# A change to a kernel

A Trainium2 kernel in raw Bass. Each change is traced through the code before it is run; then its result is given, and at the end why.

## The inputs

From the reference program:

~~~python
kernel_name = 'mk_prb_d1_jaxref_r8_d7edf2'
_drawn_inputs = setup_inputs
def setup_inputs(seed: int=0):
    np.random.seed(seed)
    _w = jnp.asarray
    def _L0_attn_setup():
        import jax, jax.numpy as jnp
        import numpy as np
        B, S, E, H = (2, 256, 256, 16)
        D = E // H
        NEG = -1e+30
        def alibi_slopes(n_heads):
            return jnp.asarray(2.0 ** (-8.0 * np.arange(1, n_heads + 1) / n_heads), dtype=jnp.float32)
        key = jax.random.key(seed)
        ks = jax.random.split(key, 5)
        sc = 0.02
        return {'x': jax.random.normal(ks[0], (B, S, E), dtype=jnp.float32), 'Wq': jax.random.normal(ks[1], (E, E), dtype=jnp.float32) * sc, 'Wk': jax.random.normal(ks[2], (E, E), dtype=jnp.float32) * sc, 'Wv': jax.random.normal(ks[3], (E, E), dtype=jnp.float32) * sc, 'Wo': jax.random.normal(ks[4], (E, E), dtype=jnp.float32) * sc, 'bo': jnp.zeros((E,), dtype=jnp.float32)}
    _L0_attn_in = _L0_attn_setup()
    def _L0_ffn_setup():
        import jax, jax.numpy as jnp
        import numpy as np
        TOP_K = 2
        key = jax.random.key(seed)
        ks = jax.random.split(key, 4)
        G, S, F, E, H = (4, 256, 256, 8, 256)
        return {'x': jax.random.normal(ks[0], (G, S, F), dtype=jnp.float32), 'router_logits': jax.random.normal(ks[1], (F, E), dtype=jnp.float32) * 0.02, 'gating_einsum': jax.random.normal(ks[2], (E, 2, H, F), dtype=jnp.float32) * 0.02, 'linear': jax.random.normal(ks[3], (E, H, F), dtype=jnp.float32) * 0.02, 'per_expert_scale': jnp.ones((E,), dtype=jnp.float32), 'router_scale': jnp.ones((F,), dtype=jnp.float32)}
    _L0_ffn_in = _L0_ffn_setup()
    _d = {'L0_attn_x': _L0_attn_in['x'], 'L0_attn_Wq': _L0_attn_in['Wq'], 'L0_attn_Wk': _L0_attn_in['Wk'], 'L0_attn_Wv': _L0_attn_in['Wv'], 'L0_attn_Wo': _L0_attn_in['Wo'], 'L0_attn_bo': _L0_attn_in['bo'], 'L0_ffn_router_logits': _L0_ffn_in['router_logits'], 'L0_ffn_gating_einsum': _L0_ffn_in['gating_einsum'], 'L0_ffn_linear': _L0_ffn_in['linear'], 'L0_ffn_per_expert_scale': _L0_ffn_in['per_expert_scale'], 'L0_ffn_router_scale': _L0_ffn_in['router_scale']}
    _x0 = _d['L0_attn_x']
    _d['L0_attn_x'] = jax.random.normal(jax.random.fold_in(jax.random.key(seed), 1), (4, 1024, 256), dtype=_x0.dtype)
    del _x0
    return _d
def setup_inputs(seed=0):
    import zlib
    import numpy as np
    out = dict(_drawn_inputs(seed))
    spreads = {'L0_attn_bo': (0.0, 0.1),
     'L0_ffn_per_expert_scale': (1.0, 0.6),
     'L0_ffn_router_scale': (1.0, 0.6)}
    factors = {'L0_attn_Wq': 8.0,
     'L0_attn_Wk': 8.0,
     'L0_attn_Wv': 3.573,
     'L0_attn_Wo': 3.581,
     'L0_ffn_router_logits': 5.078,
     'L0_ffn_gating_einsum': 4.379,
     'L0_ffn_linear': 4.382}
    for name, (base, spread) in spreads.items():
        noise = np.random.default_rng([zlib.crc32(name.encode()), seed]).standard_normal(out[name].shape)
        drawn = base * np.exp(spread * noise) if base else spread * noise
        out[name] = jnp.asarray(drawn.astype(out[name].dtype))
    for name, factor in factors.items():
        out[name] = (out[name] * factor).astype(out[name].dtype)
    return out
~~~

## The kernel

This version passes the check below. Parts that the changes do not touch are left out, as marked.

~~~python
from contextlib import ExitStack
import concourse.bass as bass
from concourse import mybir
import numpy as np
P = 128
F32 = mybir.dt.float32
BF16 = mybir.dt.bfloat16
I32 = mybir.dt.int32
U32 = mybir.dt.uint32
U16 = mybir.dt.uint16
ALU = mybir.AluOpType
ACT = mybir.ActivationFunctionType
AX_X = mybir.AxisListType.X
ds = bass.ds
B, S, D = 4, 1024, 256
NH, HD = 16, 16
TOK = B * S
NT = TOK // P
DH = D // P
NQ = NH // 4
NE, HID = 8, 256
CH = 512
NC = TOK // CH
NST = 2 * TOK // P + NE
LN_EPS, RMS_EPS = 1e-5, 1e-6
NEG = -1e30
KT = S // P
Q_PART = [0, 1, 2, 0, 1, 0]
K_PART = [0, 0, 0, 1, 1, 2]
R_ALIBI = 6 * HD
R_MAX = R_ALIBI + 6
ROWS = R_MAX + 3
VW = HD + 1
SCALE = float(HD) ** -0.5
UNITS = [
    [(0, 0, 0, 512)],
    [(0, 0, 512, 512)],
    [(0, 1, 128, 384), (384, 3, 384, 128)],
    [(0, 1, 512, 512)],
    [(0, 2, 256, 256), (256, 6, 768, 256)],
    [(0, 2, 512, 512)],
    [(0, 3, 512, 512)],
    [(0, 4, 512, 512)],
    [(0, 5, 640, 384), (384, 7, 896, 128)],
]
NU = len(UNITS)
DIAG = [[c for c, kt, q0, _ in u if q0 == kt * P] for u in UNITS]
MASKED = [sum(map(len, DIAG[:u])) for u in range(NU + 1)]
def pv_halves(unit):
    diagonal = [(c, kt, q0, P) for c, kt, q0, _ in unit if q0 == kt * P]
    if diagonal:
        return [(c + P, kt, q0 + P, w - P) for c, kt, q0, w in unit if w > P], diagonal
    (c, kt, q0, w), = unit
    return [(c, kt, q0, w // 2)], [(c + w // 2, kt, q0 + w // 2, w // 2)]
PV = [pv_halves(u) for u in UNITS]
PRING = 3
ITEMS = [(h, qt) for h in range(4) for qt in (7, 0, 1, 6, 5, 2, 3, 4)]
NI = len(ITEMS) + 1
LEAD = 12
SLOTS = 4 * NU
FIRST_PART = 24
def slot_items():
    ahead1 = [(1, k) for k in range(LEAD, NI)]
    ahead2 = [(2, k) for k in range(LEAD)]
    out, done = [], 0
    for s in range(SLOTS):
        if s < FIRST_PART:
            upto = (s + 1) * len(ahead1) // FIRST_PART
            out.append(ahead1[done:upto])
            done = upto
        else:
            n = s - FIRST_PART
            out.append(ahead2[n:n + 1])
    return out
SLOT_ITEMS = slot_items()
assert sum(map(len, SLOT_ITEMS)) == NI
def head_buffers(nc, ctx):
    sb = lambda name, shape, dt=F32: ctx.enter_context(nc.sbuf_tensor(name, shape, dt))
    sem = lambda name: ctx.enter_context(nc.semaphore(name))
    return {
        "qs": [sb(f"qs{i}", [ROWS, 4, S], BF16) for i in range(NQ)],
        "ks": [sb(f"ks{i}", [ROWS, 4, S], BF16) for i in range(NQ)],
        "vs": [sb(f"vs{i}", [P, KT, 4, VW]) for i in range(NQ)],
        "stack_in": [sem(f"stack_in{i}") for i in range(NQ)],
        "v_in": [sem(f"v_in{i}") for i in range(NQ)],
        "const_in": sem("const_in"),
    }
STACK_DMAS = 2 * len(Q_PART)
def load_quad(sp, scratch, heads, b, hq):
    parts_of = scratch["qk"][hq]
    for r in range(len(Q_PART)):
        for side, dst, part in ((0, heads["qs"][hq], Q_PART[r]), (1, heads["ks"][hq], K_PART[r])):
            src = parts_of[part, 4 * HD * side:4 * HD * (side + 1), ds(S * b, S)]
            sp.dma_start(dst[HD * r:HD * (r + 1), :, :], src.rearrange("(h d) t -> d h t", d=HD)).then_inc(heads["stack_in"][hq], 16)
    sp.dma_start(heads["vs"][hq][:, :, :, :].rearrange("p t h w -> p t (h w)"),
                 scratch["v"][hq][ds(S * b, S), :].rearrange("(t p) w -> p t w", p=P)).then_inc(heads["v_in"][hq], 16)
def project(nc, ins, scratch, keep):
    with ExitStack() as ctx:
        sb = lambda name, shape, dt=F32: ctx.enter_context(nc.sbuf_tensor(name, shape, dt))
        ps = lambda name, shape: ctx.enter_context(nc.psum_tensor(name, shape, F32))
        sem = lambda name: ctx.enter_context(nc.semaphore(name))
# ... lines 102 to 147 left out
        RING = 2
        def chunks(eng, body):
# ... lines 150 to 153 left out
            body(NC - 1, 1, False, NC // 2 - 1)
        x_rows = ins["x"].rearrange("(c t p) d -> c p t d", c=NC, p=P)
        xn_rows = scratch["xn"].rearrange("(c t p) d -> c p t d", c=NC, p=P)
        @block.sync
        def _(sp):
# ... lines 159 to 162 left out
            for q in range(NQ):
                sp.sem_inc(parts_stored[q], 16)
            sp.dma_start(w_vr[:, :, 0:D], ins["w_v"]).then_inc(weights_in, 16)
            sp.dma_start(w_vr[:, :, D:D + NE], ins["w_r"]).then_inc(weights_in, 16)
            sp.dma_start(rscale[:, :], ins["router_scale"]).then_inc(weights_in, 16)
            sp.dma_start(w_qk[:, :, :, :], ins["w_qk"]).then_inc(weights_in, 16)
            def stores(c, par, load):
                sp.wait_ge(xn_ready, c + 1)
# ... lines 171 to 173 left out
                for q in range(NQ):
                    sp.wait_ge(p3_ready, 4 * c + q + 1 + RING)
                    sp.dma_start(scratch["qk"][q].rearrange("a p t -> p a t")[:, :, ds(CH * c, CH)],
                                 parts[:, q]).then_inc(parts_stored[q], 16)
                sp.wait_ge(v_taken, 4 * c + 4 + RING)
                for q in range(NQ):
                    sp.dma_start(scratch["v"][q].rearrange("(t p) w -> p t w", p=P)[:, ds(4 * c, 4), :],
                                 vt[:, par, :, q].rearrange("p t h w -> p t (h w)")).then_inc(v_stored[par], 16)
            with sp.Fori(0, NC // 2 - 1) as i:
                stores(2 * i, 0, True)
                stores(2 * i + 1, 1, True)
            sp.wait_ge(unused_set, 2)
            sp.dma_start(scratch["map"].rearrange("(s p) c -> p s c", p=P), unused[:, :, :]).then_inc(map_stored, 16)
            stores(NC - 2, 0, False)
            stores(NC - 1, 1, False)
# ... lines 189 to 195 left out
        def _(pool):
# ... lines 197 to 204 left out
            STEPS = 3
# ... lines 206 to 219 left out
            def body(c, par, nxt, i):
                if nxt:
                    rstds(c + 1, 1 - par)
                for q in range(NQ):
                    pool.wait_ge(p2_ready, 4 * c + q + 1)
                    pool.tensor_tensor(parts[:, q, 2], rest[:, q % 2], parts[:, q, 1], ALU.subtract).then_inc(p3_ready, 1)
# ... lines 226 to 255 left out
            def body(c, par, nxt, i):
                if nxt:
                    normalise(c + 1, 1 - par, i + par)
                for q in range(NQ):
                    n = 4 * c + q
                    dve.wait_ge(p1_ready, n + 1)
                    dve.wait_ge(p3_ready, n + 1)
                    dve.tensor_tensor(rest[:, q % 2], qkpsum[:, q % 2], parts[:, q, 0], ALU.subtract).then_inc(rest_ready, 1)
                    dve.wait_ge(rest_ready, n + 1 + RING)
                    dve.tensor_copy(parts[:, q, 1], rest[:, q % 2]).then_inc(p2_ready, 1)
                if nxt:
                    evacuate(c + 1, 1 - par)
            chunks(dve, body)
        @block.scalar
        def _(act):
            act.sem_inc(v_taken, RING)
            def evacuate(c, par):
                act.wait_ge(tp_ready, 2 * c + 1)
                act.activation(xT[:, par, 0], tpsum[:, 0], ACT.Copy).then_inc(xT0_ready, 1)
            evacuate(0, 0)
            act.wait_ge(ones_set, 1)
            def body(c, par, nxt, i):
                for q in range(NQ):
                    n = 4 * c + q
                    act.wait_ge(qk_ready, n + 1)
                    act.wait_ge(parts_stored[q], 16 * (c + 1))
                    act.activation(parts[:, q, 0], qkpsum[:, q % 2], ACT.Copy).then_inc(p1_ready, 1)
                if nxt:
                    evacuate(c + 1, 1 - par)
                act.wait_ge(v_stored[par], 16 * NQ * (i + 1))
                for t in range(4):
                    act.wait_ge(v_ready, 4 * c + t + 1)
                    act.activation(vt[:, par, t].rearrange("p q h w -> p (q h) w")[:, :, 0:HD],
                                   vpsum[:, t % 2, 0:D].rearrange("p (g w) -> p g w", w=HD), ACT.Copy)
                    act.activation(keep["logits"][:, ds(4 * c + t, 1), :].rearrange("p a e -> p (a e)"),
                                   vpsum[:, t % 2, D:D + NE], ACT.Copy).then_inc(v_taken, 1)
            chunks(act, body)
# ... lines 293 to 304 left out
            def body(c, par, nxt, i):
                pe.wait_ge(xT0_ready, c + 1)
                pe.wait_ge(xT1_ready, c + 1)
                for q in range(NQ):
                    pe.wait_ge(rest_ready, 4 * c + q + 1)
                    for dh in range(DH):
                        last = pe.matmul(qkpsum[:, q % 2], w_qk[:, dh, q], xT[:, par, dh], start=dh == 0, stop=dh == DH - 1)
                    last.then_inc(qk_ready, 1)
                if nxt:
                    transposes(c + 1, 1 - par)
                for t in range(4):
                    pe.wait_ge(v_taken, 4 * c + t + 1)
                    for dh in range(DH):
                        last = pe.matmul(vpsum[:, t % 2, 0:D + NE], xT[:, par, dh, t * P:(t + 1) * P], w_vr[:, dh],
                                         start=dh == 0, stop=dh == DH - 1)
                    last.then_inc(v_ready, 1)
            chunks(pe, body)
def route(nc, ins, scratch, keep, heads):
    with ExitStack() as ctx:
        sb = lambda name, shape, dt=F32: ctx.enter_context(nc.sbuf_tensor(name, shape, dt))
        sem = lambda name: ctx.enter_context(nc.semaphore(name))
        counts = ctx.enter_context(nc.psum_tensor("counts", [P, 2, CH], F32))
# ... lines 327 to 352 left out
        scale_in = sem("scale_in")
        pool_set = sem("pool_set")
        rms_ready = sem("rms_ready")
        pool_step = sem("pool_step_r")
# ... lines 357 to 365 left out
        def _(sp):
            sp.dma_start(escale[:, :], ins["expert_scale"].partition_broadcast(P)).then_inc(scale_in, 16)
            sp.wait_ge(scale_in, 16)
            load_quad(sp, scratch, heads, 0, 0)
            for q in range(NQ):
                sp.dma_start(heads["qs"][q][R_ALIBI:R_MAX, :, :], ins["c_q"][q]).then_inc(heads["const_in"], 16)
                sp.dma_start(heads["ks"][q][R_ALIBI:ROWS, :, :], ins["c_k"]).then_inc(heads["const_in"], 16)
            for hq in range(1, 3):
                load_quad(sp, scratch, heads, 0, hq)
        @block.gpsimd
        def _(pool):
            pool.tensor_scalar(msqe[:, :], keep["msq"][:, :], RMS_EPS, None, ALU.add).then_inc(pool_step, 1)
            pool.wait_ge(pool_step, 1)
            pool.tensor_tensor(rms[:, :], msqe[:, :], keep["mhalf"][:, 0:NT], ALU.pow).then_inc(rms_ready, 1)
            pool.iota(rank_of[:, :], pattern=[[-1, NE]], base=NE, channel_multiplier=0, allow_small_or_imprecise_dtypes=True).then_inc(pool_set, 1)
            pool.iota(tile_no[:, :, :], pattern=[[1, NST], [0, NE]], base=0, channel_multiplier=0, allow_small_or_imprecise_dtypes=True).then_inc(pool_set, 1)
            pool.memset(reset[:, :, :], 1.0).then_inc(pool_step, 1)
            pool.memset(ones[:, :], 1.0).then_inc(pool_set, 1)
            pool.wait_ge(pool_step, 2)
            pool.memset(reset[:, :, 0:1], 0.0).then_inc(pool_set, 1)
            pool.wait_ge(pool_set, 4)
            pool.affine_select(out=tri[:, :], in_=ones[:, :], compare_op=ALU.is_gt, fill=0.0,
                               base=0, pattern=[[1, P]], channel_multiplier=-1).then_inc(pool_set, 1)
            for k in range(2):
                for c in range(2):
                    pool.iota(keep["entries"][:, k, :, c], pattern=[[P, NT]], base=k * c * TOK, channel_multiplier=1).then_inc(pool_set, 1)
            mask = keep["mask"]
            pool.memset(mask[:, :], 0.0).then_inc(pool_step, 1)
            pool.wait_ge(pool_step, 3)
            pool.affine_select(out=mask[:, :], in_=mask[:, :], compare_op=ALU.is_ge, fill=NEG,
                               base=S - P, pattern=[[-1, S]], channel_multiplier=1).then_inc(pool_set, 1)
        @block.tensor
        def _(pe):
            pe.wait_ge(pool_set, 5)
            pe.wait_ge(both_ready, 1)
            rhs = both[:, :, :].rearrange("p t e -> p (t e)")
            pe.matmul(counts[:, 0, 0:NT * NE], tri[:, :], rhs, start=True, stop=True)
            pe.matmul(counts[:, 1, 0:NT * NE], ones[:, :], rhs, start=True, stop=True).then_inc(counted, 1)
        @block.scalar
        def _(act):
            act.wait_ge(shifted, 1)
            act.activation(expd[:, :, :], expd[:, :, :], ACT.Exp).then_inc(exp_ready, 1)
        @block.vector
        def _(dve):
            steps = [0]
            def then(ins_):
                ins_.then_inc(dve_step, 1)
                steps[0] += 1
                dve.wait_ge(dve_step, steps[0])
            dve.wait_ge(rms_ready, 1)
            dve.wait_ge(pool_set, 10)
            dve.wait_ge(scale_in, 16)
            then(dve.tensor_scalar(rms[:, :], rms[:, :], float(D) ** -0.5, None, ALU.mult))
            then(dve.tensor_tensor(logit[:, :, :], keep["logits"][:, :, :], per_expert(rms[:, :]), ALU.mult))
            src = logit
            rank3 = rank_of[:, :].rearrange("p (a e) -> p a e", a=1).to_broadcast(E3)
            for k in range(2):
                then(dve.tensor_reduce(top[k][:, :], src[:, :, :], AX_X, ALU.max))
                then(dve.tensor_tensor(hit[:, :, :], src[:, :, :], per_expert(top[k][:, :]), ALU.is_equal))
                then(dve.tensor_tensor(key[:, :, :], hit[:, :, :], rank3, ALU.mult))
                then(dve.tensor_reduce(first[:, :], key[:, :, :], AX_X, ALU.max))
                then(dve.tensor_tensor(chosen[k][:, :, :], rank3, per_expert(first[:, :]), ALU.is_equal))
                if k == 0:
                    then(dve.scalar_tensor_tensor(masked[:, :, :].rearrange("p t e -> p (t e)"),
                                                  chosen[0][:, :, :].rearrange("p t e -> p (t e)"), NEG,
                                                  logit[:, :, :].rearrange("p t e -> p (t e)"), ALU.mult, ALU.add))
                    src = masked
            dve.tensor_tensor(expd[:, :, :], logit[:, :, :], per_expert(top[0][:, :]), ALU.subtract).then_inc(shifted, 1)
            dve.tensor_tensor(both[:, :, :], chosen[0][:, :, :], chosen[1][:, :, :], ALU.add).then_inc(both_ready, 1)
            dve.wait_ge(exp_ready, 1)
            then(dve.tensor_reduce(esum[:, :], expd[:, :, :], AX_X, ALU.add))
            then(dve.reciprocal(esum[:, :], esum[:, :]))
            then(dve.tensor_tensor(prob[:, :, :], expd[:, :, :], per_expert(esum[:, :]), ALU.mult))
            for k in range(2):
                then(dve.tensor_tensor(picked[:, :, :], prob[:, :, :], chosen[k][:, :, :], ALU.mult))
                then(dve.tensor_reduce(pk[k][:, :], picked[:, :, :], AX_X, ALU.add))
            then(dve.tensor_tensor(renorm[:, :], pk[0][:, :], pk[1][:, :], ALU.add))
            then(dve.tensor_scalar(guard[:, :], renorm[:, :], 0.0, None, ALU.is_le))
            then(dve.tensor_tensor(renorm[:, :], renorm[:, :], guard[:, :], ALU.add))
            then(dve.reciprocal(renorm[:, :], renorm[:, :]))
            scale3 = escale[:, :].rearrange("p (a e) -> p a e", a=1).to_broadcast(E3)
            for k in range(2):
                then(dve.tensor_tensor(picked[:, :, :], scale3, chosen[k][:, :, :], ALU.mult))
                then(dve.tensor_reduce(sk[:, :], picked[:, :, :], AX_X, ALU.add))
                then(dve.tensor_tensor(sk[:, :], sk[:, :], renorm[:, :], ALU.mult))
                then(dve.tensor_tensor(keep["weight"][:, k], sk[:, :], pk[k][:, :], ALU.mult))
            dve.wait_ge(counted, 1)
            view = lambda j: counts[:, j, 0:NT * NE].rearrange("p (t e) -> p e t", e=NE)
            then(dve.tensor_copy(cnt[:, :, :], view(1)))
            flat = lambda a: a[:, :, :].rearrange("p e t -> p (e t)")
            then(dve.tensor_tensor_scan(flat(run), flat(reset), flat(cnt), 0.0, ALU.mult, ALU.add))
            then(dve.tensor_scalar(total[:, :], run[:, :, NT - 1], float(P - 1), None, ALU.add))
            then(dve.tensor_copy(total_i[:, :], total[:, :]))
            then(dve.tensor_scalar(tiles_i[:, :], total_i[:, :], P.bit_length() - 1, None, ALU.arith_shift_right))
            then(dve.tensor_copy(tiles[:, :], tiles_i[:, :]))
            then(dve.tensor_tensor_scan(ends[:, :], reset[:, 0, 1:NE + 1], tiles[:, :], 0.0, ALU.mult, ALU.add))
            then(dve.tensor_tensor(base[:, :], ends[:, :], tiles[:, :], ALU.subtract))
            then(dve.tensor_scalar(base[:, :], base[:, :], float(P), None, ALU.mult))
            then(dve.tensor_tensor(pos[:, :, :], run[:, :, :], cnt[:, :, :], ALU.subtract))
            then(dve.tensor_tensor(pos[:, :, :], pos[:, :, :], view(0), ALU.add))
            then(dve.tensor_tensor(pos[:, :, :], pos[:, :, :], base[:, :].rearrange("p (e a) -> p e a", a=1).to_broadcast([P, NE, NT]), ALU.add))
            for k in range(2):
                then(dve.tensor_tensor(picked[:, :, :], pos[:, :, :].rearrange("p e t -> p t e"), chosen[k][:, :, :], ALU.mult))
                then(dve.tensor_reduce(slot_f[:, :], picked[:, :, :], AX_X, ALU.add))
                then(dve.tensor_copy(keep["slot"][:, k], slot_f[:, :]))
            then(dve.tensor_tensor(past[:, :, :], tile_no[:, :, :], ends[0:1, :].rearrange("p (a e) -> p a e", a=1).to_broadcast([1, NST, NE]), ALU.is_ge))
            then(dve.tensor_reduce(tile_f[:, :], past[:, :, :], AX_X, ALU.add))
            dve.tensor_scalar(keep["tile_expert"][:, :], tile_f[:, :], float(NE - 1), None, ALU.min).then_inc(routed, 1)
            dve.wait_ge(routed, 1)
def attend(nc, ins, scratch, keep, heads):
    with ExitStack() as ctx:
        sb = lambda name, shape, dt=F32: ctx.enter_context(nc.sbuf_tensor(name, shape, dt))
        sem = lambda name: ctx.enter_context(nc.semaphore(name))
        qs, ks, vs = heads["qs"], heads["ks"], heads["vs"]
        probs = sb("probs", [P, PRING, 4, CH])
        junk = sb("junk", [P, 2, S], BF16)
        maxima = sb("maxima", [P, 2, 4, KT])
        mrest = sb("mrest", [4 * KT, P])
        mparts = sb("mparts", [4 * KT, 2, 3, P], BF16)
        entries = sb("entries_now", [P, 2, 2, 2, 2], I32)
        slots = sb("slots", [P, 2, 2, 2], I32)
        mpsum = ctx.enter_context(nc.psum_tensor("mpsum", [P, 2, S], F32))
        spsum = ctx.enter_context(nc.psum_tensor("spsum", [P, 2, CH], F32))
        cpsum = ctx.enter_context(nc.psum_tensor("cpsum", [P, 2, CH], F32))
        stack_in, const_in, v_in = heads["stack_in"], heads["const_in"], heads["v_in"]
        mrow_in = [sem(f"mrow_in{i}") for i in range(NQ)]
        cleared = sem("cleared")
        passed = sem("passed3")
        m_ready = sem("m_ready")
        m_taken = sem("m_taken")
        max_step = sem("max_step")
        max_split = sem("max_split")
        s_ready = sem("s_ready")
        exp_done = sem("exp_done")
        masked = sem("masked")
        pv_done = sem("pv_done")
        ctx_taken = sem("ctx_taken")
        entries_in = [sem(f"entries_in{i}") for i in range(2)]
        entries_out = [sem(f"entries_out{i}") for i in range(2)]
        block = ctx.enter_context(nc.Block())
        RING = 2
# ... lines 507 to 509 left out
        def steps(eng, body):
            with eng.Fori(0, B - 1) as b:
                for hq in range(NQ):
                    body(NQ * b + hq, b, hq, lambda j: True)
            for hq in range(NQ):
                body(NQ * (B - 1) + hq, B - 1, hq, lambda j, hq=hq: hq + j < NQ)
# ... lines 516 to 518 left out
        def _(sp):
            def maxima_rows(n, hq):
                sp.wait_ge(max_split, n + 1)
                for j in range(3):
                    sp.dma_start(qs[hq][R_MAX + j:R_MAX + j + 1, :, :], mparts[:, hq % 2, j, :]).then_inc(mrow_in[hq], 16)
            def tile_entries(t, par):
                sp.dma_start(entries[:, par], keep["entries"][:, :, ds(2 * t, 2), :]).then_inc(entries_in[par], 16)
# ... lines 526 to 529 left out
            for e in range(NE):
                sp.dma_start(keep["w_gu"][:, e * DH:(e + 1) * DH], ins["w_gu"][:, e * DH:(e + 1) * DH]).then_inc(keep["w_gu_in"], 16)
            def body(t, b, hq, has):
                par = hq % 2
                if has(3):
                    sp.wait_ge(pv_done, PRING + NU * t)
                    load_quad(sp, scratch, heads, *quad(b, hq, 3))
                if has(1):
                    maxima_rows(t + 1, (hq + 1) % NQ)
                sp.wait_ge(entries_out[par], 64 * (2 * b + hq // 2 + 1))
                if has(2):
                    tile_entries(t + 2, par)
# ... lines 542 to 545 left out
        def _(pool):
            def body(t, b, hq, has):
                par = hq % 2
                wait_apart(pool, entries_in[par], 32 * (2 * b + hq // 2 + 1))
                for i in range(2):
                    for k in range(2):
                        pool.indirect_dma_start(scratch["map"], bass.IndirectOffsetOnAxis(ap=slots[:, par, k, i:i + 1].bitcast(U32), axis=0),
                                                entries[:, par, k, i, :], None).then_inc(entries_out[par], 16)
                for j in range(1, NU + 1):
                    if j == NU and not has(1):
                        continue
                    mask_unit(NU * t + j, j % NU)
            def mask_unit(n, u):
                if not DIAG[u]:
                    return
                wait_apart(pool, exp_done, 4 * n + 4 + RING)
                for c in DIAG[u]:
                    part = probs[:, u % PRING, :, c:c + P]
                    pool.affine_select(out=part, in_=part, compare_op=ALU.is_ge, fill=0.0, base=0,
                                       pattern=[[0, 4], [1, P]], channel_multiplier=-1).then_inc(masked, 1)
            mask_unit(0, 0)
            steps(pool, body)
        @block.vector
        def _(dve):
            dve.sem_inc(m_taken, RING)
            dve.memset(cpsum[:, :, :], 0.0).then_inc(cleared, 1)
            def item(t, hq, k):
                n = NI * t + k
                slot = (NI * hq + k) % RING
                dve.wait_ge(m_taken, n + 1)
                wait_apart(dve, m_ready, n + 1)
                if k < NI - 1:
                    h, qt = ITEMS[k]
                    w = (qt + 1) * P
                    last = dve.tensor_tensor_reduce(junk[:, slot, 0:w], mpsum[:, slot, 0:w], keep["mask"][:, S - w:S], 1.0, 3 * NEG,
                                                    ALU.add, ALU.max, maxima[:, hq % 2, h, qt:qt + 1])
                    last.then_inc(m_taken, 1)
                    return
                mT = mpsum[0:4 * KT, slot, 0:P]
                parts = mparts[:, hq % 2]
                dve.tensor_scalar(parts[:, 0], mT, -1.0, None, ALU.mult).then_inc(max_step, 1)
                dve.wait_ge(max_step, 3 * t + 1)
                dve.scalar_tensor_tensor(mrest[:, :], mT, -1.0, parts[:, 0], ALU.mult, ALU.subtract).then_inc(m_taken, 1)
                dve.wait_ge(m_taken, n + 1 + RING)
                dve.tensor_copy(parts[:, 1], mrest[:, :]).then_inc(max_step, 1)
                dve.wait_ge(max_step, 3 * t + 2)
                dve.tensor_tensor(parts[:, 2], mrest[:, :], parts[:, 1], ALU.subtract).then_inc(max_step, 1)
                dve.wait_ge(max_step, 3 * t + 3)
                dve.sem_inc(max_split, 1)
            for k in range(NI):
                item(0, 0, k)
            for k in range(LEAD):
                item(1, 1, k)
            def body(t, b, hq, has):
                for slot in SLOT_ITEMS:
                    for j, k in slot:
                        if has(j):
                            item(t + j, (hq + j) % NQ, k)
            steps(dve, body)
        @block.scalar
        def _(act):
            act.sem_inc(exp_done, RING)
            def exps(n, u, heads):
                for h in heads:
                    m = 4 * n + h
                    act.wait_ge(s_ready, m + 1)
                    if h == 0:
                        act.wait_ge(pv_done, n + 1)
                    act.activation(probs[:, u % PRING, h], spsum[:, h % 2], ACT.Exp, scale=SCALE).then_inc(exp_done, 1)
            exps(0, 0, range(4))
            def body(t, b, hq, has):
                for u in range(1, NU):
                    exps(NU * t + u, u, range(4))
                if has(1):
                    exps(NU * t + NU, 0, range(4))
                act.wait_ge(pv_done, NU * t + NU + PRING)
                act.activation(keep["ctxT"][:, ds(t, 1), 0:CH].rearrange("p a c -> p (a c)"), cpsum[:, 0], ACT.Copy)
                act.activation(keep["ctxT"][:, ds(t, 1), CH:S].rearrange("p a c -> p (a c)"), cpsum[:, 1], ACT.Copy).then_inc(ctx_taken, 1)
            steps(act, body)
        @block.tensor
        def _(pe):
# ... lines 627 to 630 left out
            def item(t, b, hq, k):
                n = NI * t + k
                slot = (NI * hq + k) % RING
                if k == 0:
                    pe.wait_ge(stack_in[hq], 16 * STACK_DMAS * (b + 1))
                pe.wait_ge(m_taken, n + 1)
                if k < NI - 1:
                    h, qt = ITEMS[k]
                    w = (qt + 1) * P
                    for c in range(0, w, CH):
                        e = min(w, c + CH)
                        last = pe.matmul(mpsum[:, slot, c:e], qs[hq][0:R_MAX, h, qt * P:(qt + 1) * P], ks[hq][0:R_MAX, h, c:e],
                                         start=True, stop=True)
                    last.then_inc(m_ready, 1)
                else:
                    pe.wait_ge(m_taken, n + RING)
                    pe.transpose(mpsum[0:4 * KT, slot, 0:P], maxima[:, hq % 2].rearrange("p h q -> p (h q)"), keep["ident"][:, :]).then_inc(m_ready, 1)
            def scores(n, hq, u, h):
                m = 4 * n + h
                pe.wait_ge(exp_done, m + 1)
                for c, kt, q0, w in UNITS[u]:
                    last = pe.matmul(spsum[:, h % 2, c:c + w], ks[hq][:, h, kt * P:(kt + 1) * P], qs[hq][:, h, q0:q0 + w],
                                     start=True, stop=True)
                last.then_inc(s_ready, 1)
            def weighted(n, t, b, hq, u, half):
                if half == 0:
                    pe.wait_ge(exp_done, 4 * n + 4 + RING)
                    if u == 0:
                        pe.wait_ge(v_in[hq], 16 * (b + 1))
                        pe.wait_ge(ctx_taken, t + 1)
                elif DIAG[u]:
                    pe.wait_ge(masked, MASKED[NU] * t + MASKED[u + 1])
                for c, kt, q0, w in PV[u][half]:
                    bank = q0 // CH
                    for h in range(4):
                        last = pe.matmul(cpsum[32 * h:32 * h + VW, bank, q0 - bank * CH:q0 - bank * CH + w], vs[hq][:, kt, h], probs[:, u % PRING, h, c:c + w],
                                         start=kt == 0 and half == 0, stop=kt == (3 if bank == 0 else 7), tile_position=(0, 32 * h), skip_group_check=True)
                if half == 1:
                    last.then_inc(pv_done, 1)
            for k in range(NI):
                item(0, 0, 0, k)
            pe.wait_ge(mrow_in[0], 48)
            for k in range(LEAD):
                item(1, 0, 1, k)
                if k % 3 == 0:
                    scores(0, 0, 0, k // 3)
            def body(t, b, hq, has):
                for j in range(1, NU + 1):
                    u, n = j % NU, NU * t + j
                    b1, hq1 = quad(b, hq, 1) if j == NU else (b, hq)
                    for h in range(4):
                        if j < NU or has(1):
                            if u == 0 and h == 0:
                                pe.wait_ge(mrow_in[hq1], 48 * (b1 + 1))
                            scores(n, hq1, u, h)
                        for ahead, k in SLOT_ITEMS[4 * (j - 1) + h]:
                            if has(ahead):
                                item(t + ahead, *quad(b, hq, ahead), k)
                        if h % 2 == 1:
                            weighted(n - 1, t, b, hq, j - 1, h // 2)
            steps(pe, body)
def experts(nc, ins, scratch, keep):
    RR = 4
    AHEAD = 6
    with ExitStack() as ctx:
        sb = lambda name, shape, dt=F32: ctx.enter_context(nc.sbuf_tensor(name, shape, dt))
        sem = lambda name: ctx.enter_context(nc.semaphore(name))
        w_gu = keep["w_gu"]
        w_down = sb("w_down", [P, NE * DH, D])
        rows = sb("rows", [P, RR, D])
        from_row = sb("from_row", [P, RR, 2], I32)
        to_row = sb("to_row", [P, RR, 2], I32)
        xT = sb("xTs", [P, 2, DH, P])
        gate = sb("gate", [P, 2, HID])
        hid = sb("hid", [P, 2, HID])
        hT = sb("hT", [P, 2, DH, P])
        y = sb("y", [P, 2, D])
        tp = ctx.enter_context(nc.psum_tensor("tp", [P, 2, CH], F32))
        gu = ctx.enter_context(nc.psum_tensor("gu", [P, 2, CH], F32))
        hp = ctx.enter_context(nc.psum_tensor("hp", [P, 2, CH], F32))
        yp = ctx.enter_context(nc.psum_tensor("yp", [P, 2, CH], F32))
        w_in = sem("w_in")
        from_in = [sem(f"from_in{i}") for i in range(RR)]
        to_in = [sem(f"to_in{i}") for i in range(RR)]
        rows_in = [sem(f"rows_in{i}") for i in range(RR)]
        y_out = [sem(f"y_out{i}") for i in range(RR)]
        y_free, passed = sem("y_free"), sem("passed4")
        tp_ready, xT_ready = sem("tps_ready"), sem("xTs_ready")
        gu_ready, gate_ready, hid_ready = sem("gu_ready"), sem("gate_ready"), sem("hid_ready")
        hp_ready, hT_ready = sem("hp_ready"), sem("hT_ready")
        yp_ready, y_ready = sem("yp_ready"), sem("y_ready")
        block = ctx.enter_context(nc.Block())
        slot_map = scratch["map"].rearrange("(s p) c -> s p c", p=P)
        def tiles(eng, body):
            with eng.Fori(0, NST // 2) as i:
                for par in range(2):
                    body(2 * i + par, par, i)
        @block.sync
        def _(sp):
            sp.sem_inc(tp_ready, RR)
            sp.sem_inc(y_free, RR)
            def from_rows(s, m):
                sp.wait_ge(tp_ready, s + 1)
                sp.dma_start(from_row[:, m], slot_map[ds(s, 1)].rearrange("a p c -> (a p) c")).then_inc(from_in[m], 16)
            def to_rows(s, m):
                sp.wait_ge(y_free, s + 1)
                sp.dma_start(to_row[:, m], slot_map[ds(s, 1)].rearrange("a p c -> (a p) c")).then_inc(to_in[m], 16)
            for m in range(RR):
                from_rows(m, m)
            for e in range(NE):
                sp.dma_start(w_down[:, e * DH:(e + 1) * DH], ins["w_down"][:, e * DH:(e + 1) * DH]).then_inc(w_in, 16)
            with sp.Fori(0, NST // RR - 1) as i:
                for m in range(RR):
                    from_rows(RR * (i + 1) + m, m)
                    to_rows(RR * i + m, m)
            for m in range(RR):
                to_rows(NST - RR + m, m)
        @block.gpsimd
        def _(pool):
            def gather(s, m, i):
                pool.wait_ge(from_in[m], 16 * (i + 1))
                pool.sem_inc(passed, 1)
                pool.indirect_dma_start(rows[:, m], None, scratch["xn"],
                                        bass.IndirectOffsetOnAxis(ap=from_row[:, m, 0:1].bitcast(U32), axis=0)).then_inc(rows_in[m], 16)
            def scatter(s, m, i, first=False):
                pool.wait_ge(to_in[m], 16 * (i + 1))
                pool.wait_ge(y_ready, s + 1)
                if not first:
                    pool.wait_ge(y_out[(m - 1) % RR], 16 * (i + 1 - (m == 0)))
                    pool.sem_inc(y_free, 1)
                pool.indirect_dma_start(scratch["y"], bass.IndirectOffsetOnAxis(ap=to_row[:, m, 1:2].bitcast(U32), axis=0),
                                        y[:, m % 2], None).then_inc(y_out[m], 16)
            for s in range(AHEAD):
                gather(s, s % RR, s // RR)
            scatter(0, 0, 0, first=True)
            gather(AHEAD, AHEAD % RR, AHEAD // RR)
            turns = (NST - 1 - AHEAD) // RR
            with pool.Fori(0, turns) as i:
                for j in range(1, RR + 1):
                    scatter(RR * i + j, j % RR, i + j // RR)
                    gather(RR * i + j + AHEAD, (j + AHEAD) % RR, i + (j + AHEAD) // RR)
            for s in range(RR * turns + 1, NST):
# ... lines 773 to 807 left out
        def _(dve):
            def body(s, par, i):
                dve.wait_ge(gate_ready, s + 1)
                dve.tensor_tensor(hid[:, par], gu[:, par, HID:2 * HID], gate[:, par], ALU.mult).then_inc(hid_ready, 1)
                dve.wait_ge(hp_ready, s + 1)
                dve.tensor_copy(hT[:, par].rearrange("p a t -> p (a t)"), hp[:, par, 0:HID]).then_inc(hT_ready, 1)
            tiles(dve, body)
        @block.tensor
        def _(pe):
# ... lines 817 to 834 left out
            def down(s, par):
                e = pe.value_load(keep["tile_expert"][0:1, ds(s, 1)], min_val=0, max_val=NE - 1)
                pe.wait_ge(hT_ready, s + 1)
                for dh in range(DH):
                    last = pe.matmul(yp[:, par, 0:D], hT[:, par, dh], w_down[:, ds(e * DH + dh, 1)].rearrange("p a c -> p (a c)"),
                                     start=dh == 0, stop=dh == DH - 1)
                last.then_inc(yp_ready, 1)
            rows_T(0, 0, 0)
            gate_up(0, 0)
            rows_T(1, 1, 0)
            gate_up(1, 1)
            hidden_T(0, 0)
            rows_T(2, 2, 0)
            pe.wait_ge(w_in, 16 * NE)
            with pe.Fori(0, NST // RR - 1) as i:
                for j in range(2, 2 + RR):
                    s, par = RR * i + j, j % 2
                    gate_up(s, par)
                    hidden_T(s - 1, 1 - par)
                    rows_T(s + 1, (j + 1) % RR, i + (j + 1) // RR)
                    down(s - 2, par)
            gate_up(NST - 2, 0)
            hidden_T(NST - 3, 1)
            rows_T(NST - 1, RR - 1, NST // RR - 1)
            down(NST - 4, 0)
            gate_up(NST - 1, 1)
            hidden_T(NST - 2, 0)
            down(NST - 3, 1)
            hidden_T(NST - 1, 1)
            down(NST - 2, 0)
            pe.wait_ge(y_ready, NST - 2)
            down(NST - 1, 1)
def combine(nc, ins, scratch, keep, out):
    with ExitStack() as ctx:
        sb = lambda name, shape, dt=F32: ctx.enter_context(nc.sbuf_tensor(name, shape, dt))
        sem = lambda name: ctx.enter_context(nc.semaphore(name))
        NP, PB = NT // 2, KT // 2
        LOADS = 4
        w_o = sb("w_o", [P, DH, D])
        bias = sb("bias", [P, D])
        sums = sb("sums", [P, PB, NQ, 2 * P])
        xr = sb("xr", [P, PB, 2, D])
        wts = sb("wts", [P, PB, 2, 2])
        inv = sb("inv", [P, 2, NH])
        ctxn = sb("ctxn", [P, 2, NH, HD])
        ctxnT = sb("ctxnT", [P, 2, 2, D])
        yk = sb("yk", [P, PB, 2, 2, D])
        xb = sb("xb", [P, 2, 2, D])
        acc = sb("acc", [P, 3, 2, D])
        done = sb("done", [P, 2, 2, D])
        sumsT = ctx.enter_context(nc.psum_tensor("sumsT", [P, 2, CH], F32))
        backT = ctx.enter_context(nc.psum_tensor("backT", [P, 2, CH], F32))
        proj = ctx.enter_context(nc.psum_tensor("proj", [P, 2, CH], F32))
        w_in = sem("wo_in")
        loaded = [sem(f"loaded{i}") for i in range(PB)]
        out_done = [sem(f"out_done{i}") for i in range(2)]
        sumsT_ready, inv_ready, norm_ready = sem("sumsT_ready"), sem("inv_ready"), sem("norm_ready")
        staged = sem("staged")
        backT_ready, ctxnT_ready, proj_ready = sem("backT_ready"), sem("ctxnT_ready"), sem("proj_ready")
        xb_ready, acc_ready, one_ready, pair_done = sem("xb_ready"), sem("acc_ready"), sem("one_ready"), sem("pair_done")
        block = ctx.enter_context(nc.Block())
        x_rows = ins["x"].rearrange("(g p) d -> p g d", p=P)
        y_rows = [scratch["y"][k * TOK:(k + 1) * TOK].rearrange("(g p) d -> p g d", p=P) for k in range(2)]
        out_rows = out.rearrange("(g p) d -> p g d", p=P)
        RING = 2
        def pairs(eng, body):
            with eng.Fori(0, B - 1) as b:
                for p in range(1, PB + 1):
                    body(b, p)
            for p in range(1, PB + 1):
                body(B - 1, p)
        def exists(b, p):
            return not isinstance(b, int) or PB * b + p < NP
        @block.sync
        def _(sp):
            sp.dma_start(w_o[:, :, :], ins["w_o"]).then_inc(w_in, 16)
            sp.dma_start(bias[:, :], ins["bo"].partition_broadcast(P)).then_inc(w_in, 16)
            for i in range(2):
                sp.sem_inc(out_done[i], 16)
            def load(b, p):
                g = 2 * (PB * b + p)
                sp.dma_start(xr[:, p], x_rows[:, ds(g, 2), :]).then_inc(loaded[p], 16)
                for k in range(2):
                    sp.dma_start(yk[:, p, k], y_rows[k][:, ds(g, 2), :]).then_inc(loaded[p], 16)
                sp.dma_start(wts[:, p], keep["weight"][:, :, ds(g, 2)]).then_inc(loaded[p], 16)
            def store(b, p):
                sp.wait_ge(pair_done, PB * b + p + 1 + RING)
                sp.dma_start(out_rows[:, ds(2 * (PB * b + p), 2), :], done[:, p % 2]).then_inc(out_done[p % 2], 16)
            for p in range(PB):
                load(0, p)
            with sp.Fori(0, B - 1) as b:
                for p in range(PB):
                    store(b, p)
                    load(b + 1, p)
            for p in range(PB):
                store(B - 1, p)
            for i in range(2):
                sp.wait_ge(out_done[i], 16 + 16 * (NP // 2))
        @block.gpsimd
        def _(pool):
            pool.wait_ge(w_in, 32)
            with pool.Fori(0, B) as b:
                for p in range(PB):
                    pool.wait_ge(loaded[p], 16 * LOADS * (b + 1))
                    pool.wait_ge(pair_done, PB * b + p + 1)
                    pool.tensor_tensor(xb[:, p % 2], xr[:, p], bias[:, :].rearrange("p (a d) -> p a d", a=1).to_broadcast([P, 2, D]), ALU.add).then_inc(xb_ready, 1)
        @block.tensor
        def _(pe):
            pe.sem_inc(norm_ready, 1)
            pe.wait_ge(w_in, 32)
            def turn(b, p):
                p, b = p % PB, b + p // PB
# ... lines 947 to 960 left out
            def project_pair(b, p):
                p, b = p % PB, b + p // PB
                pe.wait_ge(ctxnT_ready, PB * b + p + 1)
                for t in range(2):
                    for dh in range(DH):
                        last = pe.matmul(proj[:, p % 2, D * t:D * (t + 1)], ctxnT[:, p % 2, t, P * dh:P * (dh + 1)], w_o[:, dh],
                                         start=dh == 0, stop=dh == DH - 1)
                last.then_inc(proj_ready, 1)
# ... lines 969 to 971 left out
            def body(b, p):
                if exists(b, p):
                    turn_back(b, p)
                    if exists(b, p + 1):
                        turn(b, p + 1)
                project_pair(b, p - 1)
            pairs(pe, body)
        @block.scalar
        def _(act):
            def stage(b, p):
                p, b = p % PB, b + p // PB
                act.activation(sums[:, p], keep["ctxT"][:, ds(NQ * b, NQ), 2 * P * p:2 * P * (p + 1)], ACT.Copy).then_inc(staged, 1)
            stage(0, 0)
            stage(0, 1)
            def turned(b, p):
                    act.wait_ge(backT_ready, PB * b + p + 1)
                    act.wait_ge(pair_done, PB * b + p + 1)
                    act.activation(ctxnT[:, p % 2].rearrange("p t c -> p (t c)"), backT[:, p % 2], ACT.Copy).then_inc(ctxnT_ready, 1)
                    if exists(b, p + 2):
                        stage(b, p + 2)
            with act.Fori(0, B - 1) as b:
                for p in range(PB):
                    turned(b, p)
            for p in range(PB):
                turned(B - 1, p)
        @block.vector
        def _(dve):
            dve.sem_inc(pair_done, RING)
            dve.wait_ge(w_in, 32)
            def normalise(b, p):
                p, b = p % PB, b + p // PB
# ... lines 1003 to 1031 left out
            def body(b, p):
                if exists(b, p + 1):
                    normalise(b, p + 1)
                total_up(b, p - 1)
            pairs(dve, body)
def build(nc, ins, out):
    with ExitStack() as ctx:
        sb = lambda name, shape, dt=F32: ctx.enter_context(nc.sbuf_tensor(name, shape, dt))
        keep = {
            "ident": sb("ident", [P, P]),
            "mhalf": sb("mhalf", [P, NT]),
            "mask": sb("mask", [P, S]),
            "msq": sb("msq", [P, NT]),
            "logits": sb("logits", [P, NT, NE]),
            "weight": sb("weight", [P, 2, NT]),
            "slot": sb("slot", [P, 2, NT], I32),
            "entries": sb("entries", [P, 2, NT, 2], I32),
            "tile_expert": sb("tile_expert", [1, NST], I32),
            "w_gu": sb("w_gu", [P, NE * DH, 2 * HID]),
            "w_gu_in": ctx.enter_context(nc.semaphore("w_gu_in")),
            "ctxT": sb("ctxT", [P, B * NQ, S]),
        }
        scratch = {
            "xn": nc.dram_tensor("xn_rows", [TOK, D], F32).ap(),
            "qk": nc.dram_tensor("qk_parts", [NQ, 3, P, TOK], BF16).ap(),
            "v": nc.dram_tensor("v_rows", [NQ, TOK, 4 * VW], F32).ap(),
            "map": nc.dram_tensor("slot_map", [NST * P, 2], I32).ap(),
            "y": nc.dram_tensor("expert_rows", [2 * TOK + NST * P, D], F32).ap(),
        }
        project(nc, ins, scratch, keep)
        with ExitStack() as held:
            heads = head_buffers(nc, held)
            route(nc, ins, scratch, keep, heads)
            attend(nc, ins, scratch, keep, heads)
        experts(nc, ins, scratch, keep)
        combine(nc, ins, scratch, keep, out)
def bf16_bits(a):
    bits = np.asarray(a, np.float32).view(np.uint32)
    return (bits >> 16).astype(np.uint16)
def constants():
    slopes = (2.0 ** (-8.0 * np.arange(1, NH + 1) / NH)).astype(np.float32)
    parts, rest = [], slopes.copy()
    for _ in range(3):
        top = (rest.view(np.uint32) & np.uint32(0xFFFF0000)).view(np.float32)
        parts.append(top)
        rest = rest - top
    c_q = np.zeros((NQ, 6, 4, S), np.float32)
    for j in range(6):
        c_q[:, j] = parts[j % 3].reshape(NQ, 4, 1)
    pos = np.arange(S)
    c_k = np.ones((9, 4, S), np.float32)
    c_k[0:3] = (pos // 256 * 256)[None, None, :]
    c_k[3:6] = (pos % 256)[None, None, :]
    return bf16_bits(c_q), bf16_bits(c_k)
def kernel(L0_attn_x, L0_attn_Wq, L0_attn_Wk, L0_attn_Wv, L0_attn_Wo, L0_attn_bo, L0_ffn_router_logits,
           L0_ffn_gating_einsum, L0_ffn_linear, L0_ffn_per_expert_scale, L0_ffn_router_scale):
    import concourse.bacc as bacc
    from concourse.bass_utils import run_bass_kernel_spmd
    split = lambda w: np.asarray(w).reshape(DH, P, -1).transpose(1, 0, 2)
    wq, wk = (split(w).reshape(P, DH, NQ, 4 * HD) for w in (L0_attn_Wq, L0_attn_Wk))
    w_gu = np.asarray(L0_ffn_gating_einsum).reshape(NE, 2 * HID, DH, P).transpose(3, 0, 2, 1)
    w_down = np.asarray(L0_ffn_linear).reshape(NE, DH, P, D).transpose(2, 0, 1, 3)
    c_q, c_k = constants()
    arrays = {
        "x": np.asarray(L0_attn_x).reshape(TOK, D),
        "w_qk": np.concatenate([wq, wk], axis=3),
        "w_v": split(L0_attn_Wv),
        "w_r": split(L0_ffn_router_logits),
        "router_scale": np.asarray(L0_ffn_router_scale).reshape(DH, P).T,
        "w_o": split(L0_attn_Wo),
        "bo": np.asarray(L0_attn_bo),
        "w_gu": w_gu.reshape(P, NE * DH, 2 * HID),
        "w_down": w_down.reshape(P, NE * DH, D),
# ... lines 1105 to 1109 left out
    nc = bacc.Bacc("TRN2", target_bir_lowering=False, num_devices=1)
    ins = {}
    for name, a in arrays.items():
        ap = nc.dram_tensor(name, a.shape, mybir.dt.from_np(a.dtype), kind="ExternalInput").ap()
        ins[name[3:]] = ap.bitcast(BF16) if a.dtype == np.uint16 else ap
    out = nc.dram_tensor("out", (TOK, D), F32, kind="ExternalOutput").ap()
    build(nc, ins, out)
    r = run_bass_kernel_spmd(nc, [arrays], core_ids=[0])
    return r.results[0]["out"].reshape(B, S, D)
~~~

## The check

Each version is built for the chip and then run in the instruction-level simulator with its race detector on. The run must end, and the outputs must be finite and agree with the reference within bounds. A version can fail by a data race, a semaphore race, a deadlock, NaN or inf, wrong values, a read of memory that it has not written, or a refusal by the build. The simulator fills memory that was never written with NaN and refuses most reads of bytes that still belong to an earlier tile.

## Change 1, to the kernel above

~~~diff
--- before.py
+++ after.py
@@ -413,7 +413,7 @@
                 steps[0] += 1
                 dve.wait_ge(dve_step, steps[0])
             dve.wait_ge(rms_ready, 1)
-            dve.wait_ge(pool_set, 10)
+            dve.wait_ge(pool_set, 2)
             dve.wait_ge(scale_in, 16)
             then(dve.tensor_scalar(rms[:, :], rms[:, :], float(D) ** -0.5, None, ALU.mult))
             then(dve.tensor_tensor(logit[:, :, :], keep["logits"][:, :, :], per_expert(rms[:, :]), ALU.mult))
@@ -450,6 +450,7 @@
                 then(dve.tensor_tensor(sk[:, :], sk[:, :], renorm[:, :], ALU.mult))
                 then(dve.tensor_tensor(keep["weight"][:, k], sk[:, :], pk[k][:, :], ALU.mult))
             dve.wait_ge(counted, 1)
+            dve.wait_ge(pool_set, 4)
             view = lambda j: counts[:, j, 0:NT * NE].rearrange("p (t e) -> p e t", e=NE)
             then(dve.tensor_copy(cnt[:, :, :], view(1)))
             flat = lambda a: a[:, :, :].rearrange("p e t -> p (e t)")
@@ -472,6 +473,7 @@
             then(dve.tensor_reduce(tile_f[:, :], past[:, :, :], AX_X, ALU.add))
             dve.tensor_scalar(keep["tile_expert"][:, :], tile_f[:, :], float(NE - 1), None, ALU.min).then_inc(routed, 1)
             dve.wait_ge(routed, 1)
+            dve.wait_ge(pool_set, 10)
 def attend(nc, ins, scratch, keep, heads):
     with ExitStack() as ctx:
         sb = lambda name, shape, dt=F32: ctx.enter_context(nc.sbuf_tensor(name, shape, dt))
@@ -669,11 +671,12 @@
                     last.then_inc(pv_done, 1)
             for k in range(NI):
                 item(0, 0, 0, k)
-            pe.wait_ge(mrow_in[0], 48)
             for k in range(LEAD):
                 item(1, 0, 1, k)
-                if k % 3 == 0:
-                    scores(0, 0, 0, k // 3)
+                if k == LEAD - 4:
+                    pe.wait_ge(mrow_in[0], 48)
+                if k >= LEAD - 4:
+                    scores(0, 0, 0, k - (LEAD - 4))
             def body(t, b, hq, has):
                 for j in range(1, NU + 1):
                     u, n = j % NU, NU * t + j
@@ -689,7 +692,7 @@
                         if h % 2 == 1:
                             weighted(n - 1, t, b, hq, j - 1, h // 2)
             steps(pe, body)
-def experts(nc, ins, scratch, keep):
+def experts(nc, ins, scratch, keep, last_weights):
     RR = 4
     AHEAD = 6
     with ExitStack() as ctx:
@@ -739,6 +742,8 @@
                 from_rows(m, m)
             for e in range(NE):
                 sp.dma_start(w_down[:, e * DH:(e + 1) * DH], ins["w_down"][:, e * DH:(e + 1) * DH]).then_inc(w_in, 16)
+            sp.dma_start(last_weights["w_o"][:, :, :], ins["w_o"]).then_inc(last_weights["in"], 16)
+            sp.dma_start(last_weights["bias"][:, :], ins["bo"].partition_broadcast(P)).then_inc(last_weights["in"], 16)
             with sp.Fori(0, NST // RR - 1) as i:
                 for m in range(RR):
                     from_rows(RR * (i + 1) + m, m)
@@ -864,14 +869,13 @@
             down(NST - 2, 0)
             pe.wait_ge(y_ready, NST - 2)
             down(NST - 1, 1)
-def combine(nc, ins, scratch, keep, out):
+def combine(nc, ins, scratch, keep, last_weights, out):
     with ExitStack() as ctx:
         sb = lambda name, shape, dt=F32: ctx.enter_context(nc.sbuf_tensor(name, shape, dt))
         sem = lambda name: ctx.enter_context(nc.semaphore(name))
         NP, PB = NT // 2, KT // 2
         LOADS = 4
-        w_o = sb("w_o", [P, DH, D])
-        bias = sb("bias", [P, D])
+        w_o, bias, w_in = last_weights["w_o"], last_weights["bias"], last_weights["in"]
         sums = sb("sums", [P, PB, NQ, 2 * P])
         xr = sb("xr", [P, PB, 2, D])
         wts = sb("wts", [P, PB, 2, 2])
@@ -885,7 +889,6 @@
         sumsT = ctx.enter_context(nc.psum_tensor("sumsT", [P, 2, CH], F32))
         backT = ctx.enter_context(nc.psum_tensor("backT", [P, 2, CH], F32))
         proj = ctx.enter_context(nc.psum_tensor("proj", [P, 2, CH], F32))
-        w_in = sem("wo_in")
         loaded = [sem(f"loaded{i}") for i in range(PB)]
         out_done = [sem(f"out_done{i}") for i in range(2)]
         sumsT_ready, inv_ready, norm_ready = sem("sumsT_ready"), sem("inv_ready"), sem("norm_ready")
@@ -907,8 +910,6 @@
             return not isinstance(b, int) or PB * b + p < NP
         @block.sync
         def _(sp):
-            sp.dma_start(w_o[:, :, :], ins["w_o"]).then_inc(w_in, 16)
-            sp.dma_start(bias[:, :], ins["bo"].partition_broadcast(P)).then_inc(w_in, 16)
             for i in range(2):
                 sp.sem_inc(out_done[i], 16)
             def load(b, p):
@@ -1063,8 +1064,10 @@
             heads = head_buffers(nc, held)
             route(nc, ins, scratch, keep, heads)
             attend(nc, ins, scratch, keep, heads)
-        experts(nc, ins, scratch, keep)
-        combine(nc, ins, scratch, keep, out)
+        last_weights = {"w_o": sb("w_o", [P, DH, D]), "bias": sb("bias", [P, D]),
+                        "in": ctx.enter_context(nc.semaphore("wo_in"))}
+        experts(nc, ins, scratch, keep, last_weights)
+        combine(nc, ins, scratch, keep, last_weights, out)
 def bf16_bits(a):
     bits = np.asarray(a, np.float32).view(np.uint32)
     return (bits >> 16).astype(np.uint16)
~~~

### Trace

1. The hunks in order.
- Route, DVE start: `dve.wait_ge(pool_set, 10)` becomes 2. This touches the guards on `rank_of`, `tile_no`, `reset` and `mask`.
- Route, before the counting part: adds `dve.wait_ge(pool_set, 4)`.
- Route, DVE end: adds `dve.wait_ge(pool_set, 10)`.
- Attend, PE prologue: the `mrow_in[0]` wait and the four `scores(0, 0, 0, h)` calls move from k = 0, 3, 6, 9 to k = 8, 9, 10, 11. This touches `spsum`, `s_ready`, `exp_done` and `mpsum`.
- Experts: new argument `last_weights`, and two SP DMAs into `w_o` and `bias` that count on `wo_in`.
- Combine: local `w_o`, `bias`, `wo_in` and the two SP DMAs go; the names are taken from `last_weights`.
- Build: both buffers and the semaphore are made in the outer context, after `held` closes.

2. The `pool_set` increments, in Pool program order:
- `rank_of` iota: 1
- `tile_no` iota: 2
- `ones` memset: 3
- the second `reset` memset, `reset[:, :, 0:1]`: 4
- `tri`: 5
- four `entries` iotas: 6 to 9
- `mask` select: 10

Can the value 2 be reached by another pair, such as `rank_of` and `ones`? The Trainium skill's GPSIMD page says that cores may skew between consecutive Pool instructions, but that an instruction completes only when all eight cores have finished. Each core takes instructions in order, so `ones` cannot complete before `tile_no`. The value 2 therefore means exactly the two iotas. The existing PE wait for 5 has the same shape, with increments 6 to 9 issued freely behind it.

3. What the DVE reads between the waits for 2 and 4.
- `rms` is covered by `rms_ready`, and Pool does not write it again.
- `escale` is covered by `scale_in`.
- `rank3` reads `rank_of`, covered by increment 1.
- `logit`, `hit`, `key`, `first`, `chosen`, `masked`, `expd`, `picked` and the rest are written by the DVE itself, with ACT's in-place `Exp` between `shifted` and `exp_ready`, except `keep["logits"]`, which ACT wrote in `project`, whose block has ended.
- No read of `reset`, `mask` or `keep["entries"]` stands there.

Does Pool read anything that the DVE now overwrites earlier? `msqe` and `keep["mhalf"]` are read by the pow before `rms_ready`. Later Pool instructions touch `reset`, `ones`, `tri`, `entries` and `mask`, none of which the DVE writes.

4. `reset` is first read in `flat(reset)` of the first scan, after the wait for 4. The first memset of `reset` counts on `pool_step`, and Pool waits for `pool_step` 2 before the second memset, which carries `pool_set` 4. So value 4 covers both. In addition `counted` already follows PE's wait for 5. `tile_no` is read in `past`, covered by 2. Pool needs nothing from the DVE to reach 4 or 10, so neither added wait can block.

5. Who protects `mask` and `entries` now? Attend reads `keep["mask"]` on the DVE, and SP copies `keep["entries"]`. The DVE's last route line is now `dve.wait_ge(pool_set, 10)`. Ten increments exist in all, so 10 means all of them have completed. It stands after `dve.wait_ge(routed, 1)` and, like the old wait, before the route work ends. The guard moved but did not vanish.

6. PE prologue.
- `item(0, 0, 0, k)` runs for k = 0..32. The last one waits for `m_taken` at 32 + 2 = 34, meaning items 0..31 have been taken.
- Then `item(1, 0, 1, k)` for k = 0..8 has n = 33..41 and waits for `m_taken` n + 1 = 34..42.
- For n = 34 the value 35 needs RING 2 plus 33 taken, so the DVE must finish the read of item 32; nothing more is asked.
- The DVE's item 32 needs `m_ready` 33 from the transpose, then raises `max_step` and `max_split`. None of that waits for scores.

So items ahead of the `mrow_in[0]` wait cannot stall on it.

7. After item 8, PE waits for `mrow_in[0]` at 48: three row DMAs of 16, issued by SP once `max_split` is 1. SP's prologue lines there are partly left out. The printed `maxima_rows` needs only `max_split`, which by step 6 the DVE raises after the transpose that PE issues before the wait.

`scores(0, 0, 0, 0)` at k = 8 reads head 0 of `qs[0]` over all its rows, R_MAX to R_MAX+2 included, after that wait. The argument `k - (LEAD - 4)` gives h = 0, 1, 2, 3 for k = 8..11, each head once.

8. Does moving the four scores together make a cycle? `exp_done` starts at 2. m = 0 and m = 1 need 1 and 2, which are met. m = 2 needs 3, so ACT's first exp, which waits for `s_ready` 1 and `pv_done` 1. The `pv_done` preset of PRING lies in left-out PE lines, ahead of the items and unchanged. ACT's exps need nothing from item 10 or 11. DVE items of k = 9..11 depend on `m_ready` and the DVE's own `m_taken` alone. The chain ends with `exp_done` 6, which the first `mask_unit` and the first `weighted` wait for.

9. Is any reuse order lost because the `mrow_in[0]` wait is later? `mparts[:, 0]` is read by those row DMAs and next written at t = 2, k = 32. The matmul feeding it comes in `body`, after the PE wait; the DVE passes `m_ready` only then. Items 1, 0..8 write `maxima[:, 1]`, while the transpose of t = 0 read parity 0. `mpsum`, `spsum` and `cpsum` take 4, 2 and 2 banks, separate tensors, so scores next to items share no bank. In `body`, j = 1 starts with n = 1, as before.

10. Outer `w_o` and `bias`: 2·256·4 + 256·4 = 3072 bytes per partition. Combine's footprint is unchanged, because it already held them. Experts grow by 3072 on roughly 105 KiB of `keep` plus about 31 KiB printed, far from 208 KiB.

11. The writers. SP in experts issues both DMAs under those buffers, after `w_down`, each +16 on `wo_in`. The bytes lie where `heads` stood. Those were read in attend, whose block has ended; experts' own `w_down` was written there in the same position before. Does any expert buffer overlap `w_o`? The outer allocation stays live through experts and combine, so none can.

12. The readers. In combine Pool, PE and DVE each start with `wait_ge(w_in, 32)`, where `w_in` is now `last_weights["in"]`. Only two increments of 16 exist, so 32 means both DMAs have landed in full, even if experts end with them in flight. The DMA page names the full count as the signal. ACT reads neither buffer. Experts' local `w_in` is a different semaphore, with PE waiting for 16·NE on it, so nothing is mixed.

13. Removed lines in combine: two DMAs and no wait. SP's `load` and `store` use `loaded` and `out_done` only. The operands of the moved DMAs are the same DRAM sources and SBUF shapes, plain copies on SP. `w_gu_in` is already a semaphore raised in one block and awaited in the next, so the pattern matches. The call sites pass arguments in the new order of both signatures.

14. Weighing. No suspicion led to a failure. The riskiest new access is the DVE's early read of `rank_of` while Pool still works; `dve.wait_ge(pool_set, 2)` with Pool's in-order completion closes it. Next is `w_o` carried across blocks, closed by `pe.wait_ge(w_in, 32)`. The left-out SP prologue in attend is a small remaining uncertainty. The version is expected to pass.

Verdict before the run: it passes the check (chance of passing: 92 in 100).

### Result

The version passed the check.

## Why change 1 passed

A near version deadlocked:

~~~text
DeadlockException: Deadlock detected!
simulate(): machine quiescent with 43 timeline(s) still parked — deadlock:
  core 0 I-1995: parked on SemWait { wait: SyncWait { sync_type: semaphore, id: 163, ant_name: Some("exp_done"), wait_mode: sem_ge_imm, wait_value: Some(578), wait_reg: None }, receive_overhead_ns: 8 }
  core 0 I-4645: parked on SemWait { wait: SyncWait { sync_type: semaphore, id: 162, ant_name: Some("s_ready"), wait_mode: sem_ge_imm, wait_value: Some(576), wait_reg: None }, receive_overhead_ns: 8 }
[cut]
~~~

From that version to this one (the hunks that bear on the fault; 10 others are left out):

~~~diff
--- before.py
+++ after.py
@@ -57,7 +57,7 @@
 ITEMS = [(h, qt) for h in range(4) for qt in (7, 0, 1, 6, 5, 2, 3, 4)]
 NI = len(ITEMS) + 1
-LEAD = 8
+LEAD = 12
 SLOTS = 4 * NU
-FIRST_PART = 27
+FIRST_PART = 24
 def slot_items():
     ahead1 = [(1, k) for k in range(LEAD, NI)]
@@ -670,9 +672,10 @@
             for k in range(NI):
                 item(0, 0, 0, k)
-            pe.wait_ge(mrow_in[0], 48)
             for k in range(LEAD):
                 item(1, 0, 1, k)
-                if k % 3 == 0:
-                    scores(0, 0, 0, k // 3)
+                if k == LEAD - 4:
+                    pe.wait_ge(mrow_in[0], 48)
+                if k >= LEAD - 4:
+                    scores(0, 0, 0, k - (LEAD - 4))
             def body(t, b, hq, has):
                 for j in range(1, NU + 1):
~~~

The easiest break is the PE prologue: ACT runs `exps(0, 0, range(4))`, so exactly four head scores must be issued there.

The near version shows the cost. With `LEAD = 8`, `if k % 3 == 0:` holds at k = 0, 3 and 6 only, so `scores(0, 0, 0, 3)` is never issued. There are 9·16 = 144 units and 576 scores; one missing leaves `s_ready` at most 575. The message has `s_ready` parked on 576, which is ACT's m = 575, and `exp_done` on 578 = 4·143 + 4 + 2, the last unit's wait. The message prints no engine; the pairing follows from these values.

Here `if k >= LEAD - 4:` gives k = 8..11 and heads 0..3 for `LEAD = 12`; tied to `LEAD`, it gives four for any LEAD of 4 or more (other values not run). The kernel before the change also issued four, at k = 0, 3, 6, 9, because its LEAD was 12.

The rule is from the code: increments must reach every awaited value. The later `pe.wait_ge(mrow_in[0], 48)` precedes the first score. The moved `pool_set` waits cover `rank_of` and `tile_no` at 2, `reset` at 4, and `mask` and `entries` at 10.

On a chip. No chip run of this version is shown, and a pass in the simulator leaves that open.

The trace in hindsight. The forecast was right. Step 7 decided it by counting each head once for k = 8..11, and step 8 followed `exp_done` to 6. Step 10 is false twice: "roughly 105 KiB" of `keep` is 105504 bytes, 103.0 KiB, and "about 31 KiB printed" is 30784 bytes, 30.1 KiB; its conclusion stands. Step 13 is false where it says that SP's `load` and `store` use `loaded` and `out_done` only: `store` also waits for `pair_done`. Neither uses `w_in`, so its conclusion stands too. Steps 7 and 8 rested on left-out lines, SP's first `maxima_rows` call and PE's `pv_done` preset; step 13 rested on the unprinted `w_gu_in` wait. The pass settles, in the simulator, the early `rank_of` read, the left-out SP prologue and the cross-block `wo_in` semaphore.

To carry over. When a prologue interleaves a fixed number of score issues with a loop of adjustable length, count the issues for the loop length actually set and compare the total with the last awaited semaphore value.
